# A change to a kernel

A Trainium2 kernel in raw Bass. Each change is traced through the code before it is run; then its result is given, and at the end why.

## The inputs

From the reference program:

~~~python
kernel_name = 'mk_seq_preln_d1_jaxref_r4_9157f5'
~~~

The reference program's inputs, by name, type and shape:

~~~text
L0_attn_hidden_states: float32 [2, 1024, 512]
L0_attn_residual: float32 [2, 512, 512]
L0_attn_W_in: float32 [512, 2368]
L0_attn_conv_w: float32 [1280, 4]
L0_attn_conv_b: float32 [1280]
L0_attn_A_log: float32 [64]
L0_attn_D: float32 [64]
L0_attn_dt_bias: float32 [64]
L0_attn_norm_w: float32 [1024]
L0_attn_W_out: float32 [1024, 512]
L0_attn_mup_vector: float32 [2368]
L0_ffn_gate_w: float32 [1408, 512]
L0_ffn_up_w: float32 [1408, 512]
L0_ffn_down_w: float32 [512, 1408]
L0_ffn_gate_s: float32 [1408]
L0_ffn_up_s: float32 [1408]
L0_ffn_down_s: float32 [512]
~~~

## The kernel

This version passes the check below. Parts that the changes do not touch are left out, as marked.

~~~python
import concourse.bass as bass
from concourse import mybir
from contextlib import ExitStack
import numpy as np
F32 = mybir.dt.float32
F32R = mybir.dt.float32r
I32 = mybir.dt.int32
I16 = mybir.dt.int16
ACT = mybir.ActivationFunctionType
ALU = mybir.AluOpType
P = 128
BATCH, LEN, HID = 2, 1024, 512
D_SSM, STATE, HEADS, TAPS = 1024, 128, 64, 4
HEAD = D_SSM // HEADS
INTER = 1408
EPS = 1e-5
BLOCKS = LEN // P
TOK = BATCH * P
KT = HID // P
ZT = D_SSM // P
CT = ZT + 2
PT = ZT + CT + 1
COLS = PT * P
Q = 64
STEPS = P // Q
GROUPS = 4
GH = HEADS // GROUPS
RING = GROUPS
LOWEST = -104.0
EVENTS = 10
PIECES = EVENTS + ZT // 2
DT_AT = 2 * D_SSM + 2 * STATE
AHEAD = 1
LOGN = 12
C_MUP, C_CW, C_CB, C_D, C_NW, C_DTB, C_ALOG = 0, PT, PT + 4 * CT, PT + 5 * CT, PT + 5 * CT + ZT, PT + 5 * CT + 2 * ZT, PT + 5 * CT + 2 * ZT + 1
C_N = C_ALOG + 1
MT = INTER // P
BT = 512
NB = BATCH * LEN // BT
TT = BT // P
LOW_PARTS = 12
def log1p_coefficients():
    k = np.arange(LOGN)
    nodes = 0.5 + 0.5 * np.cos(np.pi * (2 * k + 1) / (2 * LOGN))
    cheb = np.polynomial.chebyshev.Chebyshev.fit(nodes, np.log1p(nodes) / nodes, LOGN - 1, domain=[0, 1])
    return [float(c) for c in cheb.convert(kind=np.polynomial.Polynomial, domain=[-1, 1], window=[-1, 1]).coef]
class Handover:
    def __init__(self, nc, ctx, x1_dram, gate_w, up_w, down_w):
        def sb(ctx, name, shape, dt=F32):
            return ctx.enter_context(nc.sbuf_tensor(name, shape, dt))
        def sem(name):
            return ctx.enter_context(nc.semaphore(name))
        with ExitStack() as place:
            self.win_hi, self.win_lo = (sb(place, name, [P, KT, COLS], F32R) for name in ("win_hi", "win_lo"))
        self.wg, self.wu = sb(ctx, "wg", [P, KT, INTER]), sb(ctx, "wu", [P, KT, INTER])
        self.wd = sb(ctx, "wd", [P, MT, HID])
        self.xin = sb(ctx, "x1_in_sb", [P, TT, HID])
        self.scale_d = sb(ctx, "scale_d", [P, HID])
        assert 2 * KT * COLS == 2 * KT * INTER + MT * HID + TT * HID + HID
        with ExitStack() as place:
            self.cin = sb(place, "cin", [P, CT, STEPS * BATCH, Q + TAPS - 1])
        self.xn_hi = sb(ctx, "x1n_hi", [P, KT, BT], F32R)
        sb(ctx, "past_cin", [P, CT * STEPS * BATCH * (Q + TAPS - 1) - KT * BT])
        with ExitStack() as place:
            self.mixer_xn = [sb(place, name, [P, KT, TOK], F32R) for name in ("xn_hi", "xn_lo")]
        self.xn_lo = sb(ctx, "x1n_lo", [P, KT, BT], F32R)
        assert 2 * KT * TOK == KT * BT
        self.res = sb(ctx, "res", [P, 2, HID])
        self.scales = sb(ctx, "scales", [P, 2 * MT])
        self.low_max, self.low_all = sb(ctx, "low_max", [P, LOW_PARTS]), sb(ctx, "low_all", [P, 2])
        self.low_row, self.low_any = sb(ctx, "low_row", [1, 2, P]), sb(ctx, "low_any", [1, 2])
        self.stats, self.moments = sb(ctx, "stats2", [P, TT, 6]), sb(ctx, "moments2", [P, TT, 2])
        self.spread, self.rstd = sb(ctx, "spread2", [P, TT]), sb(ctx, "rstd2", [P, TT])
        self.minus_half, self.eps = sb(ctx, "minus_half2", [P, TT]), sb(ctx, "eps2", [P, TT])
        self.x_in, self.scales_in = sem("x1_in"), sem("scales_in")
        self.gate_in, self.up_in, self.down_in = sem("gate_in"), sem("up_in"), sem("down_in")
        self.low_max_made, self.low_all_made, self.low_in, self.low_any_made = (
            sem("low_max_made"), sem("low_all_made"), sem("low_in"), sem("low_any_made"))
        self.x1_out = [sem(f"x1_out{j}") for j in range(STEPS)]
        self.zeroed = sem("zeroed2")
        self.stats_made, self.stats_seen, self.moments_made, self.eps_added, self.rstd_made = (
            sem("stats2_made"), sem("stats2_seen"), sem("moments2_made"), sem("eps2_added"), sem("rstd2_made"))
        self.xn_made, self.turned, self.xhi_made, self.split = (
            sem("x1n_made"), sem("x1n_turned"), sem("x1n_hi_made"), sem("x1n_split"))
        self.x1_by_block = x1_dram.rearrange("b l h -> (b l) h").rearrange("(j t p) h -> j p t h", t=TT, p=P)
        self.gate_t, self.up_t = gate_w.rearrange("(k p) n -> p k n", p=P), up_w.rearrange("(k p) n -> p k n", p=P)
        self.down_t = down_w.rearrange("(m p) n -> p m n", p=P)
        self.down_parts = [slice(3 * n, min(3 * n + 3, MT)) for n in range(4)]
def mixer_phase(nc, x, w_in, w_out, packed, cum_dram, whole_dram, x1_dram, mlp_packed, down_s, hand):
    with ExitStack() as ctx:
        def sb(name, shape, dt=F32):
            return ctx.enter_context(nc.sbuf_tensor(name, shape, dt))
        def sem(name):
            return ctx.enter_context(nc.semaphore(name))
        win_hi, win_lo = hand.win_hi, hand.win_lo
        wout_hi, wout_lo = sb("wout_hi", [P, ZT, HID], F32R), sb("wout_lo", [P, ZT, HID], F32R)
        ring = sb("ring", [P, RING, GH, Q])
        eye = sb("eye", [P, P])
        cin = hand.cin
        cx = sb("cx", [P, CT, STEPS * BATCH, Q])
        sz = sb("sz", [P, ZT, BATCH, P])
        xn_hi, xn_lo = hand.mixer_xn
        xpad = sb("xpad", [P, HEADS, 2 * HEAD])
        rows = sb("rows", [P, D_SSM])
        xw = sb("xw", [P, D_SSM])
        state = sb("state", [P, BATCH, D_SSM])
        skip = sb("skip", [P, ZT, P])
        sq = sb("sq", [P, ZT, P])
        g_hi, g_lo = sb("g_hi", [P, ZT, P], F32R), sb("g_lo", [P, ZT, P], F32R)
        xin = sb("xin", [P, BATCH, HID])
        xres = hand.res
        dt_v, dt_e, dt_p = sb("dt_v", [P, P]), sb("dt_e", [P, P]), sb("dt_p", [P, P])
        dts = sb("dts", [P, 4, P])
        tok = sb("tok", [P, P])
        tokd = sb("tokd", [P, STEPS, 4, HEADS])
        whole, step_decay = sb("whole", [P, BATCH * HEADS, STEPS]), sb("step_decay", [P, STEPS])
        consts = sb("consts", [P, C_N])
        neg_a = sb("neg_a", [P, 1])
        stats, moments = sb("stats", [P, BATCH, 6]), sb("moments", [P, BATCH, 2])
        spread, rstd = sb("spread", [P, BATCH]), sb("rstd", [P, BATCH])
        gvar, rs = sb("gvar", [P, STEPS]), sb("rs", [P, STEPS])
        minus_half, eps = sb("minus_half", [P, BATCH]), sb("eps", [P, BATCH])
        ones = sb("ones", [P, 1])
        causal = sb("causal", [P, Q])
        chain = sb("chain", [P, P])
        def pb(name, banks=1):
            return ctx.enter_context(nc.psum_tensor(name, [P, 512 * banks], F32))
        ps_proj = [pb("ps_proj0"), pb("ps_proj1")]
        ps_tok, ps_out = pb("ps_tok"), pb("ps_out")
        ps_x, ps_y = pb("ps_x", 2), pb("ps_y", 2)
        ps_cb, ps_tokd, ps_ss = ps_tok[:, P:P + Q], ps_tok[:, P + Q:P + Q + 4 * HEADS], ps_tok[:, 511:512]
        ps_y_by_tile = ps_y[:].rearrange("p (b m t) -> p m b t", b=BATCH, m=ZT)
        DT, CUM, RUN, TO_END = range(4)
        consts_in = sem("consts_in")
        raw_in = [sem(f"raw_in{n}") for n in range(PIECES)]
        hi_made, lo_made = sem("hi_made"), sem("lo_made")
        zeroed, filled = sem("zeroed"), sem("filled")
        a_made, a_negated = sem("a_made"), sem("a_negated")
        x_in, xres_in = sem("x_in"), [sem(f"xres_in{j}") for j in range(STEPS)]
        ring_in = [sem(f"ring_in{n}") for n in range(RING)]
        cum_out, whole_out, whole_in = sem("cum_out"), sem("whole_out"), sem("whole_in")
        x1_out = hand.x1_out
        stats_made, stats_seen, moments_made, eps_added, rstd_made = (
            sem("stats_made"), sem("stats_seen"), sem("moments_made"), sem("eps_added"), sem("rstd_made"))
        xn_made, xn_turned, xn_hi_made, xn_split = sem("xn_made"), sem("xn_turned"), sem("xn_hi_made"), sem("xn_split")
        projected, evacuated = sem("projected"), sem("evacuated")
        dt_abs, dt_exp, soft_step, dt_made, d_made, cum_made, run_made, to_end_made, end_weighed = (
            sem("dt_abs"), sem("dt_exp"), sem("soft_step"), sem("dt_made"), sem("d_made"), sem("cum_made"), sem("run_made"),
            sem("to_end_made"), sem("end_weighed"))
        halo_in, tap_first, tap_made, conv_made, halo_kept = (
            sem("halo_in"), sem("tap_first"), sem("tap_made"), sem("conv_made"), sem("halo_kept"))
        step_decayed, tokd_turned, tokd_kept = sem("step_decayed"), sem("tokd_turned"), sem("tokd_kept")
        tok_turned, tok_kept, cb_made, x_turned = sem("tok_turned"), sem("tok_kept"), sem("cb_made"), sem("x_turned")
        xpad_made, xw_made, carry_made, carry_scaled, carry_added = (
            sem("xpad_made"), sem("xw_made"), sem("carry_made"), sem("carry_scaled"), sem("carry_added"))
        diffed, clamped, faded, mixed, ring_free = sem("diffed"), sem("clamped"), sem("faded"), sem("mixed"), sem("ring_free")
        update_made, state_faded, state_made = sem("update_made"), sem("state_faded"), sem("state_made")
        skip_made, y_made, gate_made, g_hi_made, g_split, squared, sq_folded = (
            sem("skip_made"), sem("y_made"), sem("gate_made"), sem("g_hi_made"), sem("g_split"), sem("squared"),
            sem("sq_folded"))
        ss_made, gvar_made, gvar_eps, rs_made, out_made, x1_made = (
            sem("ss_made"), sem("gvar_made"), sem("gvar_eps"), sem("rs_made"), sem("out_made"), sem("x1_made"))
        x_by_block = x.rearrange("b (i p) h -> i p b h", p=P)
        x_by_step = x.rearrange("b (c t) h -> c b t h", t=Q)
        x1_by_step = x1_dram.rearrange("b (c t) h -> c b t h", t=Q)
        w_in_t = w_in.rearrange("(k p) n -> p k n", p=P)
        w_out_t = w_out.rearrange("(k p) n -> p k n", p=P)
        log_c = log1p_coefficients()
        def event_tiles(e):
            if e == 0:
                return [PT - 1]
            if e == 1:
                return [2 * ZT, 2 * ZT + 1]
            if e < 6:
                return [ZT + 2 * (e - 2), ZT + 2 * (e - 2) + 1]
            return [2 * (e - 6), 2 * (e - 6) + 1]
        def by_k(t, k):
            return t.rearrange("p (k n) -> p k n", k=k)
        landing = [xpad[:, n:n + 32, :].rearrange("p h d -> p (h d)") for n in (0, 32)] + [state[:, 0, :]]
        landing += [sz[:, n:n + 4, :, :].rearrange("p m b t -> p (m b t)") for n in (0, 4)]
        landing += [ring[:, n, :, :].rearrange("p g t -> p (g t)") for n in range(RING)]
        landing += [rows[:], xw[:]] + [t[:].rearrange("p m t -> p (m t)") for t in (xres, skip, sq)]
        LANDED_PAD, LANDED_Z, LANDED_RING, EARLY, LANDED_XRES = 3, 5, 5 + RING, EVENTS + 1, EVENTS + 2
        def piece(n):
            if n < EVENTS:
                tiles = event_tiles(n)
                cols = slice(tiles[0] * P, (tiles[-1] + 1) * P)
                return win_hi[:, :, cols], win_lo[:, :, cols], by_k(landing[n], KT)[:, :, 0:len(tiles) * P]
            k = slice(2 * (n - EVENTS), 2 * (n - EVENTS) + 2)
            return wout_hi[:, k, :], wout_lo[:, k, :], by_k(landing[n], 2)
        CONV_ORDER = [ZT, ZT + 1] + list(range(ZT))
        N_TAPS = CT * (TAPS - 1)
        def tap_at(m, k):
            n = CONV_ORDER.index(m)
            return 6 * (n // 2) + 2 * (k - 1) + n % 2
        flat = "p g t -> p (g t)"
        def col(at):
            return consts[:, at:at + 1]
        def half(b):
            return slice(b * Q, (b + 1) * Q)
        def cx_step(m, j):
            return cx[:, m, BATCH * j:BATCH * (j + 1), :].rearrange("p b t -> p (b t)")
        block = ctx.enter_context(nc.Block())
        @block.sync
        def _(sp):
            sp.dma_start(xin[:], x_by_block[0]).then_inc(x_in, 16)
            sp.dma_start(consts[:], packed).then_inc(consts_in, 16)
            for n in range(PIECES):
# ... lines 209 to 213 left out
                elif n < EVENTS:
                    at = event_tiles(n)[0] * P
                    sp.dma_start(raw, w_in_t[:, :, at:at + 2 * P]).then_inc(raw_in[n], 16)
                else:
                    k = 2 * (n - EVENTS)
                    sp.dma_start(raw, w_out_t[:, k:k + 2, :]).then_inc(raw_in[n], 16)
            def store_cum(i):
                sp.wait_ge(cum_made, i + 1)
                for j in range(STEPS):
                    sp.dma_start(cum_dram[bass.ds(i, 1), j, :, :].rearrange("a r t -> (a r) t"),
                                 dts[:, CUM, half(j)]).then_inc(cum_out, 16)
            def store_whole(i):
                sp.wait_ge(step_decayed, i + 1)
                sp.dma_start(whole_dram[bass.ds(i, 1), :, :].rearrange("a r j -> r (a j)"), step_decay[:]).then_inc(whole_out, 16)
            def load_whole(i, first):
                sp.wait_ge(whole_out, 16 * i + 16)
                if not first:
                    sp.wait_ge(state_faded, STEPS * i)
                sp.dma_start(whole[:].rearrange("p r j -> p (r j)"),
                             whole_dram[bass.ds(i, 1), :, :].rearrange("a r j -> a (r j)").to_broadcast([P, BATCH * HEADS * STEPS])).then_inc(whole_in, 16)
            def load_cums(i, j, g, opening=False):
                if not opening:
                    sp.wait_ge(ring_free, GROUPS * (STEPS * i + j - 1) + g + 1)
                for b in range(BATCH):
                    src = cum_dram[bass.ds(i, 1), j, b * HEADS + g * GH:b * HEADS + (g + 1) * GH, :].rearrange("a h t -> a (h t)")
                    sp.dma_start(ring[half(b), g, :, :].rearrange(flat),
                                 src.to_broadcast([Q, GH * Q])).then_inc(ring_in[g], 16)
            def load_res(i, j, first):
# ... lines 242 to 245 left out
                for b in range(BATCH):
                    sp.dma_start(xres[half(b), j, :],
                                 x_by_step[bass.ds(STEPS * i + j, 1), b, :, :].rearrange("a t h -> (a t) h")).then_inc(xres_in[j], 16)
            def store_x1(i, j):
                sp.wait_ge(x1_made, STEPS * i + j + 1)
                for b in range(BATCH):
                    sp.dma_start(x1_by_step[STEPS * i + j, b, :, :], xres[half(b), j, :]).then_inc(x1_out[j], 16)
            def load_x(i):
                sp.wait_ge(xn_turned, 2 * i)
                sp.dma_start(xin[:], x_by_block[i]).then_inc(x_in, 16)
            def body(i, first, last):
                if not first:
                    store_x1(i - 1, 0)
                load_res(i, 0, first)
                for g in range(GROUPS):
                    load_cums(i, 1, g)
                if not first:
                    store_x1(i - 1, 1)
                load_res(i, 1, first)
                if i + 2 < BLOCKS:
                    load_x(i + 2)
                if not last:
                    store_cum(i + 1)
                    store_whole(i + 1)
                    sp.wait_ge(cum_out, 32 * i + 64)
                    for g in range(GROUPS):
                        load_cums(i + 1, 0, g)
                    load_whole(i + 1, False)
# ... lines 274 to 296 left out
            sp.dma_start(hand.low_row[:, 0, :], hand.low_all[:, 0:1]).then_inc(hand.low_in, 16)
        @block.gpsimd
        def _(pool):
            pool.memset(minus_half[:], -0.5).then_inc(zeroed, 1)
            pool.memset(eye[:], 0.0).then_inc(zeroed, 1)
            pool.memset(causal[:], 1.0).then_inc(zeroed, 1)
            pool.memset(chain[:], 1.0).then_inc(zeroed, 1)
            pool.memset(cin[:, :, 0:BATCH, 0:TAPS - 1], 0.0).then_inc(zeroed, 1)
            pool.memset(ones[:], 1.0).then_inc(zeroed, 1)
            pool.memset(eps[:], EPS).then_inc(zeroed, 1)
            pool.memset(hand.minus_half[:], -0.5).then_inc(hand.zeroed, 1)
            pool.memset(hand.eps[:], EPS).then_inc(hand.zeroed, 1)
            pool.wait_ge(zeroed, 7)
            pool.affine_select(out=eye[:], in_=eye[:], compare_op=ALU.not_equal, fill=1.0, base=0,
                               pattern=[[-1, P]], channel_multiplier=1).then_inc(filled, 1)
            def norm_scale(j):
                pool.wait_ge(moments_made, 2 * j + 2)
                pool.tensor_tensor(spread[:], moments[:, :, 1], eps[:], ALU.add).then_inc(eps_added, 1)
                pool.wait_ge(eps_added, j + 1)
                pool.tensor_tensor(rstd[:], spread[:], minus_half[:], ALU.pow).then_inc(rstd_made, 1)
            def normalise(j):
                pool.wait_ge(rstd_made, j + 1)
                for b in range(BATCH):
                    pool.tensor_scalar(xin[:, b, :], xin[:, b, :], moments[:, b, 0:1], rstd[:, b:b + 1],
                                       ALU.subtract, ALU.mult).then_inc(xn_made, 1)
            norm_scale(0)
            pool.memset(chain[:, 0::Q], 0.0).then_inc(filled, 1)
            pool.wait_ge(rstd_made, 1)
            for b in range(BATCH):
                pool.wait_ge(filled, b + 2)
                pool.affine_select(out=causal[half(b), :], in_=causal[half(b), :], compare_op=ALU.is_ge, fill=0.0, base=0,
                                   pattern=[[1, Q]], channel_multiplier=-1).then_inc(filled, 1)
            pool.wait_ge(filled, 4)
            pool.wait_ge(a_made, 1)
            pool.tensor_scalar(neg_a[:], neg_a[:], -1.0, None, ALU.mult).then_inc(a_negated, 1)
            pool.wait_ge(lo_made, LANDED_PAD)
            pool.memset(xpad[:], 0.0).then_inc(zeroed, 1)
            pool.memset(state[:], 0.0).then_inc(zeroed, 1)
            def diff(i, j, g):
                c = STEPS * i + j
                pool.wait_ge(ring_in[g], 32 * (c + 1))
                pool.wait_ge(tokd_kept, c + 1)
                own = tokd[:, j, CUM, g * GH:(g + 1) * GH].unsqueeze(2).to_broadcast([P, GH, Q])
                pool.tensor_tensor(ring[:, g, :, :], own, ring[:, g, :, :], ALU.subtract).then_inc(diffed, 1)
            def fade_state(i, j):
                c = STEPS * i + j
                pool.wait_ge(whole_in, 16 * i + 16)
                pool.wait_ge(carry_made, c + 1)
                pool.wait_ge(state_made, STEPS * c)
                s = state[:].rearrange("p b (h d) -> p (b h) d", d=HEAD)
                pool.tensor_tensor(s, s, whole[:, :, j:j + 1].to_broadcast([P, BATCH * HEADS, HEAD]),
                                   ALU.mult).then_inc(state_faded, 1)
            def fold_squares(c):
                pool.wait_ge(squared, c + 1)
                n = ZT // 2
                pool.tensor_tensor(sq[:, 0:n, :], sq[:, 0:n, :], sq[:, n:, :], ALU.add).then_inc(sq_folded, 1)
            def rms_scale(c, j):
                pool.wait_ge(gvar_made, c + 1)
                pool.tensor_tensor(gvar[:, j:j + 1], gvar[:, j:j + 1], eps[:, 0:1], ALU.add).then_inc(gvar_eps, 1)
                pool.wait_ge(gvar_eps, c + 1)
                pool.tensor_tensor(rs[:, j:j + 1], gvar[:, j:j + 1], minus_half[:, 0:1], ALU.pow).then_inc(rs_made, 1)
            def body(i, first, last):
                for j in range(STEPS):
                    c = STEPS * i + j
                    opening, closing = first and j == 0, last and j == 1
                    if j == 0 and not last:
                        norm_scale(i + 1)
                        normalise(i + 1)
                    if not opening:
                        fold_squares(c - 1)
                    if not closing:
                        fade_state(i, j)
                    if not opening:
                        rms_scale(c - 1, 1 - j)
                    if not closing:
                        for g in range(GROUPS):
                            diff(i + j, 1 - j, g)
            pool.wait_ge(filled, 4)
            for g in range(GROUPS):
                diff(0, 0, g)
            body(0, True, False)
            for i in range(1, BLOCKS - 1):
                body(i, False, False)
            body(BLOCKS - 1, False, True)
            pool.wait_ge(hand.zeroed, 2)
            pool.wait_ge(hand.moments_made, TT)
            pool.tensor_tensor(hand.spread[:], hand.moments[:, :, 1], hand.eps[:], ALU.add).then_inc(hand.eps_added, 1)
            pool.wait_ge(hand.eps_added, 1)
            pool.tensor_tensor(hand.rstd[:], hand.spread[:], hand.minus_half[:], ALU.pow).then_inc(hand.rstd_made, 1)
            fold_squares(STEPS * BLOCKS - 1)
            rms_scale(STEPS * BLOCKS - 1, 1)
        @block.scalar
        def _(act):
            act.wait_ge(consts_in, 16)
            act.activation(neg_a[:], col(C_ALOG), ACT.Exp).then_inc(a_made, 1)
            def weight_hi(n):
                act.wait_ge(raw_in[n], 32 if n == 0 else 16)
                hi, lo, raw = piece(n)
                if n < EVENTS:
                    act.activation(hi, raw, ACT.Copy).then_inc(hi_made, 1)
                    return
                for k in range(2):
                    made = act.activation(hi[:, k, :], raw[:, k, :], ACT.Copy, scale=col(C_NW + 2 * (n - EVENTS) + k))
                made.then_inc(hi_made, 1)
            def norm_hi(j, b):
                act.wait_ge(xn_turned, 2 * j + b + 1)
                act.activation(xn_hi[:, :, b * P:(b + 1) * P], ps_proj[b][:].rearrange("p (k t) -> p k t", k=KT),
                               ACT.Copy).then_inc(xn_hi_made, 1)
            def evacuate(j, e):
                act.wait_ge(projected, EVENTS * j + e + 1)
# ... lines 407 to 432 left out
            def make_run(i):
# ... lines 434 to 438 left out
                for j in range(STEPS):
                    at = (j + 1) * Q - 1
                    made = act.activation(dts[:, TO_END, half(j)], dts[:, CUM, half(j)], ACT.Exp, scale=-1.0,
                                          bias=dts[:, CUM, at:at + 1])
                made.then_inc(to_end_made, 1)
            def first_taps(j, tiles):
# ... lines 445 to 457 left out
            def conv_silu(j, tiles):
                for m in tiles:
                    act.wait_ge(tap_made, N_TAPS * j + tap_at(m, TAPS - 1) + 1)
                    act.activation(cx[:, m, :, :], cx[:, m, :, :], ACT.Silu).then_inc(conv_made, 1)
            def keep_halo(j):
                act.wait_ge(tap_made, N_TAPS * (j + 1))
                act.activation(cin[:, :, 0:BATCH, 0:TAPS - 1], cin[:, :, BATCH:, Q:], ACT.Copy).then_inc(halo_kept, 1)
            def keep_tok(c):
                act.wait_ge(tok_turned, c + 1)
                act.activation(tok[:], ps_tok[:, 0:P], ACT.Copy).then_inc(tok_kept, 1)
            def keep_tokd(i, j):
                c = STEPS * i + j
                act.wait_ge(tokd_turned, c + 1)
                act.activation(tokd[:, j, :, :].rearrange("p n h -> p (n h)"), ps_tokd, ACT.Copy).then_inc(tokd_kept, 1)
            def clamp(c, g):
                act.wait_ge(diffed, GROUPS * c + g + 1)
                act.activation(ring[:, g, :, :], ring[:, g, :, :], ACT.Relu).then_inc(clamped, 1)
            def fade(c, g):
                act.wait_ge(clamped, GROUPS * c + g + 1)
                act.activation(ring[:, g, :, :], ring[:, g, :, :], ACT.Exp, scale=-1.0).then_inc(faded, 1)
            def make_skip(i, j):
                act.wait_ge(conv_made, CT * (i + 1))
                act.wait_ge(y_made, STEPS * i + j)
                for m in range(ZT):
                    made = act.activation(skip[:, m, :], cx_step(m, j), ACT.Copy, scale=col(C_D + m))
                made.then_inc(skip_made, 1)
            def gate_hi(c):
                act.wait_ge(gate_made, c + 1)
                act.wait_ge(out_made, c)
                act.activation(g_hi[:].rearrange("p m (b t) -> p m b t", b=BATCH), ps_y_by_tile, ACT.Copy).then_inc(g_hi_made, 1)
            def square(c):
                act.wait_ge(g_split, c + 1)
                act.wait_ge(ss_made, c)
                act.activation(sq[:].rearrange("p m (b t) -> p m b t", b=BATCH), ps_y_by_tile, ACT.Square).then_inc(squared, 1)
            def mean_square(c, j):
                act.wait_ge(ss_made, c + 1)
                act.wait_ge(rs_made, c)
                act.activation(gvar[:, j:j + 1], ps_ss, ACT.Copy, scale=1.0 / D_SSM).then_inc(gvar_made, 1)
            def store_x1(i, j):
                act.wait_ge(x1_made, STEPS * i + j + 1)
                for b in range(BATCH):
                    act.dma_start(x1_by_step[STEPS * i + j, b, :, :], xres[half(b), j, :]).then_inc(x1_out[j], 16)
            def body(i, first, last):
                c = STEPS * i
# ... lines 502 to 605 left out
            def mlp_norm_hi(t):
                act.wait_ge(hand.turned, t + 1)
                act.activation(hand.xn_hi[:, :, t * P:(t + 1) * P], ps_proj[t % 2][:].rearrange("p (k t) -> p k t", k=KT),
                               ACT.Copy).then_inc(hand.xhi_made, 1)
# ... lines 610 to 614 left out
        def _(dve):
# ... lines 616 to 633 left out
            def norm_lo(j, b):
                dve.wait_ge(xn_hi_made, 2 * j + b + 1)
                t = slice(b * P, (b + 1) * P)
                dve.tensor_tensor(xn_lo[:, :, t], ps_proj[b][:].rearrange("p (k t) -> p k t", k=KT), xn_hi[:, :, t],
                                  ALU.subtract).then_inc(xn_split, 1)
            def soft(j, n):
                dve.wait_ge(soft_step, LOGN * j + n)
                dve.scalar_tensor_tensor(dt_p[:], dt_p[:], log_c[LOGN - 1 - n], dt_e[:], ALU.add, ALU.mult).then_inc(soft_step, 1)
            def make_dt(j, opening=False):
                dve.wait_ge(soft_step, LOGN * (j + 1))
                if not opening:
                    dve.wait_ge(tokd_turned, STEPS * j)
                dve.tensor_tensor(dts[:, DT, :], dt_v[:], dt_p[:], ALU.add).then_inc(dt_made, 1)
            def make_d(j):
                dve.wait_ge(dt_made, j + 1)
                dve.tensor_scalar(dt_p[:], dts[:, DT, :], neg_a[:], LOWEST, ALU.mult, ALU.max).then_inc(d_made, 1)
            def make_cum(j, opening=False):
                dve.wait_ge(d_made, j + 1)
                if not opening:
                    dve.wait_ge(cum_out, 32 * j)
                dve.tensor_tensor_scan(dts[:, CUM, :], chain[:], dt_p[:], 0.0, ALU.mult, ALU.add).then_inc(cum_made, 1)
            def weigh_to_end(j):
                dve.wait_ge(to_end_made, j + 1)
                dve.tensor_tensor(dts[:, TO_END, :], dts[:, TO_END, :], dts[:, DT, :], ALU.mult).then_inc(end_weighed, 1)
            def conv_tap(j, tiles, k):
                for m in tiles:
# ... lines 660 to 663 left out
                    dve.scalar_tensor_tensor(cx[:, m, :, :], cin[:, m, :, k:k + Q], col(C_CW + 4 * m + k),
                                             cx[:, m, :, :], ALU.mult, ALU.add).then_inc(tap_made, 1)
            def conv_taps(j, tiles):
                for k in range(1, TAPS):
                    conv_tap(j, tiles, k)
            def mask_cb(c):
                dve.wait_ge(tok_kept, c + 1)
                if c == 0:
                    dve.wait_ge(filled, 4)
                dve.tensor_tensor(ps_cb, ps_cb, causal[:], ALU.mult).then_inc(cb_made, 1)
            by_pair = xpad[:].rearrange("p (q o) d -> p q (o d)", o=2)
            PAIR = HEADS // 2
            def xpad_half(odd):
                at = odd * 3 * HEAD
                return by_pair[:, :, at:at + HEAD]
            def pick(by_head, odd):
                v = by_head.rearrange("p (q o) -> p q o", o=2)[:, :, odd:odd + 1]
                return v.to_broadcast([P, PAIR, HEAD])
            def by_head_half(t, odd):
                return t.rearrange("p (q o d) -> p q o d", o=2, d=HEAD)[:, :, odd, :]
            def spread_heads(j, what):
                return tokd[:, j, what, :].unsqueeze(2).to_broadcast([P, HEADS, HEAD])
# ... lines 686 to 694 left out
            def make_xw(i, j):
                c = STEPS * i + j
                dve.wait_ge(update_made, 2 * c)
                dve.tensor_tensor(xw[:].rearrange(by_head, d=HEAD), ps_x[:].rearrange(by_head, d=HEAD), spread_heads(j, TO_END),
                                  ALU.mult).then_inc(xw_made, 1)
            def scale_carry(i, j):
                c = STEPS * i + j
                dve.wait_ge(carry_made, c + 1)
                dve.wait_ge(carry_added, c)
                dve.tensor_tensor(rows[:].rearrange(by_head, d=HEAD), ps_x[:].rearrange(by_head, d=HEAD), spread_heads(j, RUN),
                                  ALU.mult).then_inc(carry_scaled, 1)
            def mix(c, g):
                dve.wait_ge(faded, GROUPS * c + g + 1)
                dve.wait_ge(cb_made, c + 1)
                dve.tensor_tensor(ring[:, g, :, :], ring[:, g, :, :], ps_cb.unsqueeze(1).to_broadcast([P, GH, Q]),
                                  ALU.mult).then_inc(mixed, 1)
            def update_state(c, h):
                dve.wait_ge(update_made, 2 * c + h + 1)
                dve.wait_ge(state_faded, c + 1)
                s = state[:, :, h * 512:(h + 1) * 512]
                dve.tensor_tensor(s, s, ps_x[:].rearrange("p (b n) -> p b n", b=BATCH), ALU.add).then_inc(state_made, 1)
            def make_y(c):
                dve.wait_ge(ring_free, GROUPS * (c + 1))
                dve.wait_ge(skip_made, c + 1)
                dve.tensor_tensor(ps_y_by_tile, ps_y_by_tile, skip[:].rearrange("p m (b t) -> p m b t", b=BATCH),
                                  ALU.add).then_inc(y_made, 1)
            def gate(i, j):
                dve.wait_ge(y_made, STEPS * i + j + 1)
                dve.wait_ge(evacuated, EVENTS * i + EVENTS)
                dve.tensor_tensor(ps_y_by_tile, ps_y_by_tile, sz[:, :, :, half(j)], ALU.mult).then_inc(gate_made, 1)
            def gate_lo(c):
                dve.wait_ge(g_hi_made, c + 1)
                dve.tensor_tensor(g_lo[:].rearrange("p m (b t) -> p m b t", b=BATCH), ps_y_by_tile,
                                  g_hi[:].rearrange("p m (b t) -> p m b t", b=BATCH), ALU.subtract).then_inc(g_split, 1)
            def make_x1(c):
# ... lines 730 to 733 left out
                dve.scalar_tensor_tensor(xres[:, j, :], ps_out[:], rs[:, j:j + 1], xres[:, j, :],
                                         ALU.mult, ALU.add).then_inc(x1_made, 1)
            def body(i, first, last):
                c = STEPS * i
# ... lines 738 to 809 left out
                gate(i, 1)
            def low_halves_max(at, raw):
                low = raw.bitcast(I16).rearrange("p (n half) -> p n half", half=2)[:, :, 0]
                dve.tensor_reduce(hand.low_max[:, at:at + 1], low, mybir.AxisListType.X, ALU.max,
                                  apply_absolute_value=True).then_inc(hand.low_max_made, 1)
            def gate_low_max():
                for k in range(KT):
                    dve.wait_ge(hand.gate_in, 16 * KT)
                    low_halves_max(k, hand.wg[:, k, :])
# ... lines 819 to 833 left out
            def mlp_normalise():
                dve.wait_ge(hand.rstd_made, 1)
                for t in range(TT):
                    dve.tensor_scalar(hand.xin[:, t, :], hand.xin[:, t, :], hand.moments[:, t, 0:1], hand.rstd[:, t:t + 1],
                                      ALU.subtract, ALU.mult).then_inc(hand.xn_made, 1)
            def mlp_norm_lo(t):
                dve.wait_ge(hand.xhi_made, t + 1)
                dve.tensor_tensor(hand.xn_lo[:, :, t * P:(t + 1) * P], ps_proj[t % 2][:].rearrange("p (k t) -> p k t", k=KT),
                                  hand.xn_hi[:, :, t * P:(t + 1) * P], ALU.subtract).then_inc(hand.split, 1)
# ... lines 843 to 886 left out
        def _(pe):
            def turn_xn(j, b, opening=False):
# ... lines 889 to 891 left out
                for k in range(KT):
                    made = pe.transpose(ps_proj[b][:, k * P:(k + 1) * P], xin[:, b, k * P:(k + 1) * P], eye[:])
                made.then_inc(xn_turned, 1)
            def project(j, e, halves=(0, 1)):
                tiles = event_tiles(e)
                for h in halves[:len(tiles)]:
                    if h == 0 and e < 2:
                        pe.wait_ge(xn_split, 2 * j + 2)
                    elif h == 0:
                        pe.wait_ge(evacuated, EVENTS * j + e - 1)
                    m = tiles[h]
                    out = ps_proj[e % 2][:, h * TOK:(h + 1) * TOK]
                    cols = slice(m * P, (m + 1) * P)
                    for k in range(KT):
                        pe.matmul(out, win_hi[:, k, cols], xn_hi[:, k, :], start=(k == 0), stop=False)
                        pe.matmul(out, win_hi[:, k, cols], xn_lo[:, k, :], start=False, stop=False)
                        made = pe.matmul(out, win_lo[:, k, cols], xn_hi[:, k, :], start=False, stop=(k == KT - 1))
                    if m == tiles[-1]:
                        made.then_inc(projected, 1)
            def turn_tokd(i, j):
                c = STEPS * i + j
                pe.wait_ge(end_weighed, i + 1)
                pe.wait_ge(tokd_kept, c)
                if j == 1:
                    pe.wait_ge(mixed, GROUPS * c)
                elif c >= 2:
                    pe.wait_ge(gvar_made, c - 1)
                for n in range(4):
                    for b in range(BATCH):
                        made = pe.matmul(ps_tokd[half(b), n * HEADS:(n + 1) * HEADS], dts[half(b), n, half(j)], eye[half(b), half(b)],
                                         start=True, stop=True)
                made.then_inc(tokd_turned, 1)
            def turn_tok(i, j):
                c = STEPS * i + j
                pe.wait_ge(conv_made, CT * i + 2)
                pe.wait_ge(tokd_kept, c + 1)
                if c >= 2:
                    pe.wait_ge(gvar_made, c - 1)
                pe.transpose(ps_tok[:, 0:P], cx_step(ZT, j), eye[:])
                for b in range(BATCH):
                    made = pe.matmul(ps_tok[half(b), P:P + Q], cx[:, ZT, BATCH * j + b, :], cx[:, ZT + 1, BATCH * j + b, :], start=True, stop=True)
                made.then_inc(tok_turned, 1)
            def turn_x(i, j):
                c = STEPS * i + j
                pe.wait_ge(conv_made, CT * (i + 1))
                pe.wait_ge(state_made, STEPS * c)
                for m in range(ZT):
                    made = pe.transpose(ps_x[:, m * P:(m + 1) * P], cx_step(m, j), eye[:])
                made.then_inc(x_turned, 1)
            def carry(i, j):
                c = STEPS * i + j
                pe.wait_ge(xpad_made, 2 * c + 2)
                pe.wait_ge(xw_made, c + 1)
                for h in range(2):
                    for b in range(BATCH):
                        made = pe.matmul(ps_x[half(b), h * 512:(h + 1) * 512], cx[:, ZT + 1, BATCH * j + b, :],
                                         state[:, b, h * 512:(h + 1) * 512], start=True, stop=True)
                made.then_inc(carry_made, 1)
            def add_carry(c):
                pe.wait_ge(carry_scaled, c + 1)
                pe.wait_ge(squared, c)
                for m in range(ZT):
                    for b in range(BATCH):
                        made = pe.matmul(ps_y[:, b * 512 + m * Q:b * 512 + (m + 1) * Q], rows[half(b), m * P:(m + 1) * P], eye[half(b), half(b)],
                                         start=(m == 0), stop=False, skip_group_check=True)
                made.then_inc(carry_added, 1)
            def group(c, g):
                pe.wait_ge(mixed, GROUPS * c + g + 1)
                for q in range(2):
                    for n in range(GH // 8):
                        for pair in range(4):
                            h = 8 * n + 2 * pair + q
                            for b in range(BATCH):
                                at = b * 512 + (2 * g + n) * Q
                                made = pe.matmul(ps_y[32 * pair:32 * pair + 32, at:at + Q], xpad[half(b), g * GH + h, :],
                                                 ring[half(b), g, h, :], start=False, stop=(q == 1), skip_group_check=True)
                made.then_inc(ring_free, 1)
            def update(c, h):
                if h == 0:
                    pe.wait_ge(carry_scaled, c + 1)
                else:
                    pe.wait_ge(state_made, STEPS * c + 1)
                for b in range(BATCH):
                    made = pe.matmul(ps_x[:, b * 512:(b + 1) * 512], tok[half(b), :], xw[half(b), h * 512:(h + 1) * 512],
                                     start=True, stop=True)
                made.then_inc(update_made, 1)
            def project_out(c, tiles=range(ZT)):
                if tiles[0] == 0:
                    pe.wait_ge(g_split, c + 1)
                    pe.wait_ge(x1_made, c)
                    if isinstance(c, int) and c == 0:
                        pe.wait_ge(lo_made, PIECES)
                for k in tiles:
                    pe.matmul(ps_out[:], g_hi[:, k, :], wout_hi[:, k, :], start=(k == 0), stop=False)
                    pe.matmul(ps_out[:], g_hi[:, k, :], wout_lo[:, k, :], start=False, stop=False)
                    made = pe.matmul(ps_out[:], g_lo[:, k, :], wout_hi[:, k, :], start=False, stop=(k == ZT - 1))
                if tiles[-1] == ZT - 1:
                    made.then_inc(out_made, 1)
            def sum_squares(c):
                pe.wait_ge(sq_folded, c + 1)
                pe.wait_ge(mixed, min(GROUPS * (c + 2), GROUPS * STEPS * BLOCKS))
                if c % STEPS == 1 and c < STEPS * BLOCKS - 1:
                    pe.wait_ge(tokd_kept, c + 3)
                for m in range(ZT // 2):
                    made = pe.matmul(ps_ss, sq[:, m, :], ones[:], start=(m == 0), stop=(m == ZT // 2 - 1))
                made.then_inc(ss_made, 1)
            FIRST_HALF, SECOND_HALF = range(0, ZT // 2), range(ZT // 2, ZT)
            def body(i, first, last):
                c = STEPS * i
                turn_tok(i, 0)
                if not first:
                    project(i, 6)
                turn_x(i, 0)
                if not first:
                    project(i, 7)
                carry(i, 0)
                if not first:
                    project_out(c - 1, FIRST_HALF)
                add_carry(c)
                group(c, 0)
                if first:
                    pe.wait_ge(lo_made, EVENTS)
                project(i, 8)
                group(c, 1)
                update(c, 0)
                turn_tokd(i, 1)
                project(i, 9)
                group(c, 2)
                if not last:
                    turn_xn(i + 1, 0)
                    turn_xn(i + 1, 1)
                if not first:
                    sum_squares(c - 1)
                update(c, 1)
                group(c, 3)
                if not first:
                    project_out(c - 1, SECOND_HALF)
                if not last:
                    project(i + 1, 0)
                c = STEPS * i + 1
                turn_tok(i, 1)
                if not last:
                    project(i + 1, 1)
                turn_x(i, 1)
                if not last:
                    project(i + 1, 2)
                carry(i, 1)
                if not last:
                    project(i + 1, 3)
                add_carry(c)
                group(c, 0)
                if not last:
                    project(i + 1, 4)
                group(c, 1)
                if not last:
                    update(c, 0)
                    project(i + 1, 5)
                group(c, 2)
                project_out(c - 1, FIRST_HALF)
                sum_squares(c - 1)
                if not last:
                    update(c, 1)
                group(c, 3)
                if not last:
                    turn_tokd(i + 1, 0)
                project_out(c - 1, SECOND_HALF)
# ... lines 1058 to 1070 left out
            def mlp_turn(t):
# ... lines 1072 to 1076 left out
                for k in range(KT):
                    made = pe.transpose(ps_proj[t % 2][:, k * P:(k + 1) * P], hand.xin[:, t, k * P:(k + 1) * P], eye[:])
                made.then_inc(hand.turned, 1)
            mlp_turn(0)
# ... lines 1081 to 1086 left out
def mlp_phase(nc, out, hand):
    with ExitStack() as ctx:
        def sb(name, shape, dt=F32):
            return ctx.enter_context(nc.sbuf_tensor(name, shape, dt))
        def sem(name):
            return ctx.enter_context(nc.semaphore(name))
# ... lines 1093 to 1097 left out
        scales, scale_d = hand.scales, hand.scale_d
        eye = sb("eye2", [P, P])
        minus_half, eps = hand.minus_half, hand.eps
        stats, moments, spread, rstd = hand.stats, hand.moments, hand.spread, hand.rstd
        pb = [ctx.enter_context(nc.psum_tensor(f"pb{n}", [P, BT], F32)) for n in range(8)]
# ... lines 1103 to 1115 left out
        def t_cols(t):
            return slice(t * P, (t + 1) * P)
        FIRST_TILES = 3
# ... lines 1119 to 1121 left out
            def load_x(j):
                sp.dma_start(xin[:], x_by_block[bass.ds(j, 1)].rearrange("a p t h -> (a p) t h")).then_inc(x_in, 16)
# ... lines 1124 to 1129 left out
            def body(j, first, last):
                for t in range(TT):
                    if t == 1 and not (first or last):
                        sp.wait_ge(turned, TT * j + TT)
                        load_x(j + 1)
                    sp.wait_ge(stored[t % 2], AHEAD + 16 * (2 * j + t // 2))
                    sp.dma_start(res[:, t % 2, :], x_by_block[bass.ds(j, 1), :, t, :].rearrange("a p h -> (a p) h")).then_inc(res_in[t % 2], 16)
                    if t >= 1:
                        store(j, t - 1)
                store(j, TT - 1)
            def store(j, t):
                sp.wait_ge(out_ready, AHEAD + TT * j + t + 1)
                sp.dma_start(out_by_block[bass.ds(j, 1), :, t, :].rearrange("a p h -> (a p) h"), res[:, t % 2, :]).then_inc(stored[t % 2], 16)
# ... lines 1143 to 1151 left out
        def _(pool):
            pool.sem_inc(out_ready, AHEAD)
            pool.memset(eye[:], 0.0).then_inc(zeroed, 1)
            pool.wait_ge(zeroed, 1)
            pool.affine_select(out=eye[:], in_=eye[:], compare_op=ALU.not_equal, fill=1.0, base=0,
                               pattern=[[-1, P]], channel_multiplier=1).then_inc(filled, 1)
            def norm_scale(j):
                pool.wait_ge(moments_made, TT * j + TT)
                pool.tensor_tensor(spread[:], moments[:, :, 1], eps[:], ALU.add).then_inc(eps_added, 1)
                pool.wait_ge(eps_added, j + 1)
                pool.tensor_tensor(rstd[:], spread[:], minus_half[:], ALU.pow).then_inc(rstd_made, 1)
            def body(j, first, last):
                if not (first or last):
                    norm_scale(j + 1)
                for t in range(TT):
                    pool.wait_ge(down_scaled, AHEAD + TT * j + t + 1)
                    pool.wait_ge(res_in[t % 2], 16 * (2 * j + t // 2 + 1))
                    pool.tensor_tensor(res[:, t % 2, :], res[:, t % 2, :], hidden[:, t % 2, :], ALU.add).then_inc(out_ready, 1)
            pool.wait_ge(hand.down_in, 16 * len(hand.down_parts))
            for m in range(MT):
                pool.tensor_copy(wd_hi[:, m, :], wd[:, m, :]).then_inc(down_hi_made, 1)
# ... lines 1173 to 1185 left out
            def norm_hi(j, t):
                act.wait_ge(turned, TT * j + t + 1)
                act.activation(xn_hi[:, :, t_cols(t)], ps_t[t % 2][:].rearrange("p (k t) -> p k t", k=KT), ACT.Copy).then_inc(xhi_made, 1)
            def body(j, first, last):
                for m in range(MT):
                    n = MT * j + m
                    act.wait_ge(gu_made, n + 1)
                    if m >= 2:
                        act.wait_ge(hidden_made, AHEAD + n - 1)
                    else:
                        act.wait_ge(hidden_made, AHEAD + MT * j)
                    act.activation(silu_g[:, m % 2, :], ps_g[m % 2][:], ACT.Silu, scale=scales[:, m:m + 1]).then_inc(silu_made, 1)
                    if first and m + FIRST_TILES < MT:
                        weights_hi(m + FIRST_TILES)
                    act.wait_ge(hidden_made, AHEAD + n + 1)
                    act.activation(h_hi[:, m, :], hidden[:, m % 2, :], ACT.Copy).then_inc(hhi_made, 1)
                if not last:
                    for t in range(TT):
                        norm_hi(j + 1, t)
# ... lines 1205 to 1212 left out
        def _(dve):
# ... lines 1214 to 1221 left out
            def normalise(j):
                dve.wait_ge(rstd_made, j + 1)
                for t in range(TT):
                    dve.tensor_scalar(xin[:, t, :], xin[:, t, :], moments[:, t, 0:1], rstd[:, t:t + 1],
                                      ALU.subtract, ALU.mult).then_inc(xn_made, 1)
            def norm_lo(j, t):
                dve.wait_ge(xhi_made, TT * j + t + 1)
                dve.tensor_tensor(xn_lo[:, :, t_cols(t)], ps_t[t % 2][:].rearrange("p (k t) -> p k t", k=KT),
                                  xn_hi[:, :, t_cols(t)], ALU.subtract).then_inc(split, 1)
            def scale_down(j, t):
                dve.wait_ge(down_made, TT * j + t + 1)
                if t >= 2:
                    dve.wait_ge(out_ready, AHEAD + TT * j + t - 1)
                dve.tensor_tensor(hidden[:, t % 2, :], ps_o[t % 2][:], scale_d[:], ALU.mult).then_inc(down_scaled, 1)
            def down_low_max(n):
                dve.wait_ge(hand.down_in, 16 * len(hand.down_parts))
                low = wd[:, hand.down_parts[n], :].bitcast(I16).rearrange("p m (n half) -> p m n half", half=2)[:, :, :, 0]
                dve.tensor_reduce(hand.low_max[:, 2 * KT + n:2 * KT + n + 1], low, mybir.AxisListType.XY, ALU.max,
                                  apply_absolute_value=True).then_inc(hand.low_max_made, 1)
            def all_low_max():
                dve.wait_ge(hand.low_max_made, LOW_PARTS)
                dve.tensor_reduce(hand.low_all[:, 1:2], hand.low_max[:, 2 * KT:], mybir.AxisListType.X, ALU.max,
                                  apply_absolute_value=True).then_inc(hand.low_all_made, 1)
            def body(j, first, last):
                for m in range(MT):
                    n = MT * j + m
                    if first and m == MT - 1:
                        dve.wait_ge(low_row_in, 16)
                        dve.tensor_reduce(hand.low_any[:, 1:2], hand.low_row[:, 1, :], mybir.AxisListType.X, ALU.max,
                                          apply_absolute_value=True).then_inc(hand.low_any_made, 1)
                    dve.wait_ge(silu_made, n + 1)
                    if m >= 2:
                        dve.wait_ge(h_split, n - 1)
                    else:
                        dve.wait_ge(out_ready, AHEAD + TT * j)
                    dve.scalar_tensor_tensor(hidden[:, m % 2, :], ps_u[m % 2][:], scales[:, MT + m:MT + m + 1],
                                             silu_g[:, m % 2, :], ALU.mult, ALU.mult).then_inc(hidden_made, 1)
                    if first and m < len(hand.down_parts):
                        down_low_max(m)
                    if first and m == len(hand.down_parts):
                        all_low_max()
                    dve.wait_ge(hhi_made, n + 1)
                    dve.tensor_tensor(h_lo[:, m, :], hidden[:, m % 2, :], h_hi[:, m, :], ALU.subtract).then_inc(h_split, 1)
                    if m == 2 and not last:
                        norm(j + 1)
                    if m == 5 and not last:
                        normalise(j + 1)
                dve.wait_ge(h_split, MT * j + MT)
                scale_down(j, 0)
                scale_down(j, 1)
                if not last:
                    for t in range(TT):
                        norm_lo(j + 1, t)
                scale_down(j, 2)
                scale_down(j, 3)
# ... lines 1277 to 1283 left out
        def _(pe):
            def turn(j, t):
# ... lines 1286 to 1288 left out
                for k in range(KT):
                    made = pe.transpose(ps_t[t % 2][:, k * P:(k + 1) * P], xin[:, t, k * P:(k + 1) * P], eye[:])
                made.then_inc(turned, 1)
            def product(out_ps, w, cols, exact):
# ... lines 1293 to 1349 left out
def kernel(**inputs):
# ... lines 1351 to 1353 left out
    A, M = "L0_attn_", "L0_ffn_"
    def by_tile(v, width=P):
        return v.reshape(-1, width).T
# ... lines 1357 to 1372 left out
    d = {name: nc.dram_tensor(name, v.shape, mybir.dt.from_np(v.dtype), kind="ExternalInput").ap() for name, v in arrays.items()}
    out = nc.dram_tensor("out", (BATCH, LEN, HID), F32, kind="ExternalOutput").ap()
    cum_dram = nc.dram_tensor("cum_dram", (BLOCKS, STEPS, BATCH * HEADS, Q), F32, kind="Internal").ap()
    whole_dram = nc.dram_tensor("whole_dram", (BLOCKS, BATCH * HEADS, STEPS), F32, kind="Internal").ap()
    x1_dram = nc.dram_tensor("x1_dram", (BATCH, LEN, HID), F32, kind="Internal").ap()
# ... lines 1378 to 1384 left out
~~~

## The check

Each version is built for the chip and then run in the instruction-level simulator with its race detector on. The run must end, and the outputs must be finite and agree with the reference within bounds. A version can fail by a data race, a semaphore race, a deadlock, NaN or inf, wrong values, a read of memory that it has not written, or a refusal by the build. The simulator fills memory that was never written with NaN and refuses most reads of bytes that still belong to an earlier tile.

## Change 1, to the kernel above

~~~diff
--- before.py
+++ after.py
@@ -32,6 +32,7 @@
 DT_AT = 2 * D_SSM + 2 * STATE
 AHEAD = 1
 LOGN = 12
+FOLDS = (ZT // 2, ZT // 4, ZT // 8)
 C_MUP, C_CW, C_CB, C_D, C_NW, C_DTB, C_ALOG = 0, PT, PT + 4 * CT, PT + 5 * CT, PT + 5 * CT + ZT, PT + 5 * CT + 2 * ZT, PT + 5 * CT + 2 * ZT + 1
 C_N = C_ALOG + 1
 MT = INTER // P
@@ -129,7 +130,7 @@
         ps_tok, ps_out = pb("ps_tok"), pb("ps_out")
         ps_x, ps_y = pb("ps_x", 2), pb("ps_y", 2)
         ps_cb, ps_tokd, ps_ss = ps_tok[:, P:P + Q], ps_tok[:, P + Q:P + Q + 4 * HEADS], ps_tok[:, 511:512]
-        ps_y_by_tile = ps_y[:].rearrange("p (b m t) -> p m b t", b=BATCH, m=ZT)
+        ps_y_by_tile = ps_y[:].rearrange("p (m b t) -> p m b t", b=BATCH, m=ZT)
         DT, CUM, RUN, TO_END = range(4)
         consts_in = sem("consts_in")
         raw_in = [sem(f"raw_in{n}") for n in range(PIECES)]
@@ -348,8 +349,10 @@
                                    ALU.mult).then_inc(state_faded, 1)
             def fold_squares(c):
                 pool.wait_ge(squared, c + 1)
-                n = ZT // 2
-                pool.tensor_tensor(sq[:, 0:n, :], sq[:, 0:n, :], sq[:, n:, :], ALU.add).then_inc(sq_folded, 1)
+                for f, n in enumerate(FOLDS):
+                    if f > 0:
+                        pool.wait_ge(sq_folded, len(FOLDS) * c + f)
+                    pool.tensor_tensor(sq[:, 0:n, :], sq[:, 0:n, :], sq[:, n:2 * n, :], ALU.add).then_inc(sq_folded, 1)
             def rms_scale(c, j):
                 pool.wait_ge(gvar_made, c + 1)
                 pool.tensor_tensor(gvar[:, j:j + 1], gvar[:, j:j + 1], eps[:, 0:1], ALU.add).then_inc(gvar_eps, 1)
@@ -951,9 +954,7 @@
                 pe.wait_ge(carry_scaled, c + 1)
                 pe.wait_ge(squared, c)
                 for m in range(ZT):
-                    for b in range(BATCH):
-                        made = pe.matmul(ps_y[:, b * 512 + m * Q:b * 512 + (m + 1) * Q], rows[half(b), m * P:(m + 1) * P], eye[half(b), half(b)],
-                                         start=(m == 0), stop=False, skip_group_check=True)
+                    made = pe.transpose(ps_y[:, m * P:(m + 1) * P], rows[:, m * P:(m + 1) * P], eye[:])
                 made.then_inc(carry_added, 1)
             def group(c, g):
                 pe.wait_ge(mixed, GROUPS * c + g + 1)
@@ -962,7 +963,7 @@
                         for pair in range(4):
                             h = 8 * n + 2 * pair + q
                             for b in range(BATCH):
-                                at = b * 512 + (2 * g + n) * Q
+                                at = (2 * g + n) * P + b * Q
                                 made = pe.matmul(ps_y[32 * pair:32 * pair + 32, at:at + Q], xpad[half(b), g * GH + h, :],
                                                  ring[half(b), g, h, :], start=False, stop=(q == 1), skip_group_check=True)
                 made.then_inc(ring_free, 1)
@@ -988,13 +989,11 @@
                 if tiles[-1] == ZT - 1:
                     made.then_inc(out_made, 1)
             def sum_squares(c):
-                pe.wait_ge(sq_folded, c + 1)
+                pe.wait_ge(sq_folded, len(FOLDS) * (c + 1))
                 pe.wait_ge(mixed, min(GROUPS * (c + 2), GROUPS * STEPS * BLOCKS))
                 if c % STEPS == 1 and c < STEPS * BLOCKS - 1:
                     pe.wait_ge(tokd_kept, c + 3)
-                for m in range(ZT // 2):
-                    made = pe.matmul(ps_ss, sq[:, m, :], ones[:], start=(m == 0), stop=(m == ZT // 2 - 1))
-                made.then_inc(ss_made, 1)
+                pe.matmul(ps_ss, sq[:, 0, :], ones[:], start=True, stop=True).then_inc(ss_made, 1)
             FIRST_HALF, SECOND_HALF = range(0, ZT // 2), range(ZT // 2, ZT)
             def body(i, first, last):
                 c = STEPS * i
~~~

### Trace

1. The diff, hunk by hunk.
   - Constant `FOLDS = (4, 2, 1)`, since `ZT` is 8.
   - `ps_y_by_tile`: column order of the two-bank `ps_y` changes from (b, m, t) to (m, b, t).
   - `fold_squares`: one Pool add becomes three, each adding 1 to `sq_folded`; buffer `sq`.
   - `add_carry`: sixteen 64-column matmuls into `ps_y` become eight 128-column `pe.transpose` calls; reads `rows` and `eye`.
   - `group`: the column `at` into `ps_y` changes.
   - `sum_squares`: waits `sq_folded` at `3 * (c + 1)` and does one matmul on `sq[:, 0, :]` instead of four.

2. Column map of the new layout. `ps_y` has 1024 fp32 columns, 512 per bank. With m=8, b=2, t=64, element (m, b, t) is at column `128m + 64b + t`. Tiles 0 to 3 fill bank 0 and tiles 4 to 7 fill bank 1. The transpose for m writes columns 128m to 128m+127, where token row `64b + t` of `rows` becomes column `128m + 64b + t`. `group` uses `at = (2 * g + n) * P + b * Q`. For g=0, n=0, b=0 that is 0; for g=1, n=1, b=1 it is 448, ending at 512; for g=3, n=1, b=1 it is 960, ending at 1024. All three agree, and no 64- or 128-column output crosses a bank. The indices are consistent.

3. Readers of the new view. `make_y`, `gate`, `gate_lo`, `gate_hi` and `square` all go through `ps_y_by_tile`, paired with SBUF tensors viewed "p m (b t) -> p m b t" or with `sz[:, :, :, half(j)]`. Shapes are [128, 8, 2, 64] on both sides. No printed reader still uses the old order.

4. Squares: does the three-step fold count correctly?
   - For c=0: fold f=0 waits `squared` 1 and brings `sq_folded` to 1. Then f=1 waits 1 and brings it to 2, and f=2 waits 2 and brings it to 3. `sum_squares(0)` waits 3.
   - For c=7: the waits are 22 and 23, the final value 24, and PE waits 24.
   - For c=15: the waits are 46 and 47, and PE waits 48.
   - The outputs `sq[:, 0:n]` do not overlap the second inputs `sq[:, n:2n]`. Each later fold waits for the previous one, which covers Pool-to-Pool reads.
   - The next `square(c)` waits `ss_made` at c, so it cannot overwrite `sq` before PE has read it.
   The fold leaves the full eight-tile sum in `sq[:, 0, :]`.

5. The single sum matmul. `lhsT` is [128, 128], `ones` is [128, 1], and the output is the one column `ps_ss`, with `start=True, stop=True`. That replaces a group opened by `start=(m == 0)` at the same column, so the clearing of the `ps_tok` bank happens once, as before. The waits on `mixed` and `tokd_kept` stay. The value equals the old sum apart from rounding.

6. Ordering around the `ps_y` banks. Could PE transpose into a bank that another engine still reads? `add_carry` keeps `pe.wait_ge(squared, c)`; `square` waits `g_split`, so DVE's last read and ACT's last read of step c-1 are behind it. `make_y` waits `ring_free` at `4(c+1)`, past all group writes. `gate` waits `y_made`, and `gate_hi` waits `gate_made`. No collision appears, although tiles of both batches now share a bank.

7. Operands of the transpose. `rows` is [128, 1024] F32, a slice is [128, 128], `eye` is [128, 128] F32, and the output is fp32 PSUM. `carry_scaled` at c+1 orders DVE's write of `rows` before it, and `eye` already serves `turn_x`. `scale_carry` waits `carry_added` at c before overwriting `rows`, and the last transpose increments that semaphore. The operands are legal and written.

8. Accumulation: do the `group` matmuls, all with `start=False`, still add onto the carry? In the old code each bank b received `start=(m == 0)` once, at m=0, on the matmul covering all 128 partitions. For m=1 to 7 the write had `start=False`, found its bits clear, overwrote, and set the bits. After the loop all 512 columns of each bank had their bits set, and `group` accumulated.

9. The new loop calls `pe.transpose` with no start flag, so its effect on the bits has to be settled. `turn_x` writes fp32 transposes to `ps_x`, where `carry` and `update` matmuls left bits set at earlier steps, and the passing kernel needs fresh values there. A transpose that merely obeyed set bits would have added to the old state update. An fp32 transpose therefore overwrites, and in the accumulate flags that means the first-matmul flag. The Trainium skill (PSUM) says such a write clears the bits of the whole 2 KiB bank on the quadrants written and then sets only those of its own columns; the data of the other columns remains.

10. Bit state by hand, bank 0, all four quadrants:
   - m=0: bits set on columns 0-127.
   - m=1: all cleared, set on 128-255.
   - m=2: all cleared, set on 256-383.
   - m=3: all cleared, set on 384-511.
   Bank 1 goes the same way with m=4 to 7 and ends with only columns 896-1023 set. The carry data is present in all eight tiles, but six tiles have their bits clear.

11. Then `group(c, 0)`, with q=0, n=0, pair=0, b=0, writes partitions 0-31, columns 0-63 with `start=False`. The bit is clear, so the product replaces the carry and sets the bit. The q=1 matmul into the same place finds it set and adds. For g=0 tiles 0 and 1 lose the carry. For g=1, n=0 tile 2 loses it and n=1 (tile 3) keeps it. For g=2 tiles 4 and 5 lose it. For g=3 tile 6 loses it and tile 7 keeps it. No printed instruction rewrites the carry or sets those bits between: the DVE writes come later, and they never change bits.

12. Does the loss matter? At c=0 `state` is zero from `pool.memset(state[:], 0.0)`, so the carry is zero and the step comes out right. From c=1 on, `state` holds the update of step 0, and `rows` holds C times state, weighed by `RUN`. Losing it in six of eight tiles removes the inter-step term of the scan for three quarters of the channels in 15 of 16 steps. Nothing becomes non-finite: the overwriting values are written and finite. Each transpose is a write of its own, and the matmuls carry `skip_group_check=True`, so no printed check stops it.

13. Lines left out, such as `finish` and `make_xpad`, might use `sq_folded` or `ps_y`, but they lie outside `add_carry` and `group`, which are fully printed and hold the fault. Weighing: layout, fold counts, bank order and operand legality all close. The clearing of bits by each of the four transposes per bank is certain on every schedule from step 1. The forecast is finite outputs that differ from the reference, the carried state being missing from six tiles. The remaining doubt is how large that term is against the bounds, and whether the builder objects first.

Verdict before the run: it gives wrong values (chance of passing: 6 in 100).

### Result

The version failed with a data race.

~~~text
PsumBankConflict: PSUM bank conflict (core 0): PE WRITE(ps_y) and the earlier PE WRITE(ps_y) both use PSUM bank 6, partitions 0-31, and nothing orders them: the earlier instruction is PE instruction #220 and engine PE is only synchronized with PE instructions through #211. PSUM collision: two Tensor Engine matmuls from different row tiles (stationary operands at SBUF partitions 0 and 64, tiling mode 64x32) write the same PSUM bank quadrant (partitions 0-31 and 0-31) without ordering. The PE array runs different row tiles of one tiling mode concurrently; on trn2 this is NRT error 1004 (PSUM_COLLISION) at 4 or more fp32 columns per matmul and silently wrong sums at 1-2 columns.
Prior Instruction I-4315 :  PE Matmult wait:S[mixed]>=1 out=[dt.float32@ps_y_set:[[1024, 32], [1, 64]]] in=[dt.float32@ring_set:[[4096, 64], [1, 64]], dt.float32@xpad_set:[[2048, 64], [1, 32]]] start_tensor_calc=False stop_tensor_calc=False tile_size=(64, 32) tile_position=(0, 0) 
Current Instruction I-4316 :  PE Matmult out=[dt.float32@ps_y_set+64:[[1024, 32], [1, 64]]] in=[dt.float32@ring_set+262144:[[4096, 64], [1, 64]], dt.float32@xpad_set+131072:[[2048, 64], [1, 32]]] start_tensor_calc=False stop_tensor_calc=False tile_size=(64, 32) tile_position=(64, 0) 
~~~

## Trying a fix

Both instructions are `group(c, 0)` matmuls: I-4315 reads partitions 0-63 (b=0) and writes `ps_y` at 0; I-4316 reads partitions 64-127 (b=1) and writes at 64. The new `at = (2 * g + n) * P + b * Q` puts both row tiles in bank 6, where the old `b * 512` gave each its own bank. Queue order does not order row tiles of one tiling mode, and the Trainium skill (PSUM) calls this a collision. A repair that keeps the new layout must order b=0 before b=1, and b=1 before the next group's b=0 where both write the same bank. Restoring the old layout would split a 128-column carry write across banks. Behind this stands the fault of trace steps 8 to 11: every transpose clears its bank's bits. An identity matmul per tile, opening each bank once, keeps the eight writes.

~~~diff
--- before.py
+++ after.py
@@ -162,4 +162,5 @@
         ss_made, gvar_made, gvar_eps, rs_made, out_made, x1_made = (
             sem("ss_made"), sem("gvar_made"), sem("gvar_eps"), sem("rs_made"), sem("out_made"), sem("x1_made"))
+        batch_mixed = sem("batch_mixed")
         x_by_block = x.rearrange("b (i p) h -> i p b h", p=P)
         x_by_step = x.rearrange("b (c t) h -> c b t h", t=Q)
@@ -955,13 +956,18 @@
                 pe.wait_ge(squared, c)
                 for m in range(ZT):
-                    made = pe.transpose(ps_y[:, m * P:(m + 1) * P], rows[:, m * P:(m + 1) * P], eye[:])
+                    made = pe.matmul(ps_y[:, m * P:(m + 1) * P], rows[:, m * P:(m + 1) * P], eye[:],
+                                     start=(m % (ZT // 2) == 0), stop=False, skip_group_check=True)
                 made.then_inc(carry_added, 1)
             def group(c, g):
                 pe.wait_ge(mixed, GROUPS * c + g + 1)
-                for q in range(2):
-                    for n in range(GH // 8):
-                        for pair in range(4):
-                            h = 8 * n + 2 * pair + q
-                            for b in range(BATCH):
+                pe.wait_ge(ring_free, GROUPS * c + g)
+                for b in range(BATCH):
+                    if b == 1:
+                        made.then_inc(batch_mixed, 1)
+                        pe.wait_ge(batch_mixed, GROUPS * c + g + 1)
+                    for q in range(2):
+                        for n in range(GH // 8):
+                            for pair in range(4):
+                                h = 8 * n + 2 * pair + q
                                 at = (2 * g + n) * P + b * Q
                                 made = pe.matmul(ps_y[32 * pair:32 * pair + 32, at:at + Q], xpad[half(b), g * GH + h, :],
~~~

Each b=1 half waits for the b=0 half's last matmul through `batch_mixed`, and each group waits for the previous group's `ring_free`. Both counts rise by one per group, so no wait lacks its increment. The carry opens bank 0 at m=0 and bank 1 at m=4, so all bits are set before `group` adds. Remaining risks are one more semaphore, a left-out use of `ps_y` in the old order, and a detector view of the full-array carry beside half-array tiles. These seem small. Chance of passing: 85 in 100.

The patched version passed the check.

The pass confirms that ordering the row tiles ends the race; it was not run on a chip. The patch cures the fault and gives up the overlap of the two batches and `pe.transpose`. "Every transpose clears its bank's bits" is unproven: the PSUM page's statement is about transposes of 1- or 2-byte elements, and these are fp32. The identity matmul was not tested alone. The `ring_free` waits at g=2 and g=0 are more than needed, since the bank changes there.

## Why change 1 failed

Different row tiles of one tiling mode may not access one PSUM bank and quadrant at the same time, and queue order does not order them. The message states the rule, and so does the Trainium skill (PSUM). Before the change the bank followed b, so within a bank `group` always used one row tile and needed no wait.

A chip would be harmed: each matmul has 64 columns, and the skill page gives error 1004 at 4 or more.

The trace in hindsight. Step 6 went wrong: "No collision appears, although tiles of both batches now share a bank." It checked PE only against DVE and ACT and never PE against itself. Step 2 worked out b=0 and b=1 columns in one bank but tested only bank crossing. Step 13 repeated the slip when it counted bank order among the points that close.

Steps 9 to 12 were overconfident, and step 13 called the clearing of bits certain. The PSUM page says a 1- or 2-byte transpose clears the bits whatever its flag; it reports that an fp32 transpose set the bit on its own outputs. Its flag here was inferred from `turn_x`. The printed runs leave the point open: the first stopped at the race, and the patched version replaces the transposes by matmuls with a start flag.

To carry over. When a change moves PSUM output columns, list for each pair of matmuls with no wait between them the operands' start partition (the row tile), the bank and the output quadrant. Two row tiles on one bank and quadrant with no wait can collide even on the same engine.
